# Splitting the packed edge counts with an integer mask and shift on the Vector engine, and the handshakes between ACT, DVE, Pool and PE around it

A Trainium2 kernel in raw Bass, reviewed for correctness before it was run.

## The reference

~~~python
import numpy as np
import jax
import jax.numpy as jnp
def _softmax(x, axis=-1):
    return jax.nn.softmax(x, axis=axis)
def _gelu(x):
    return jax.nn.gelu(x, approximate=True)
def _silu(x):
    return jax.nn.silu(x)
def _sigmoid(x):
    return jax.nn.sigmoid(x)
def _layernorm(x, axis=-1, eps=1e-05):
    m = jnp.mean(x, axis=axis, keepdims=True)
    v = jnp.var(x, axis=axis, keepdims=True)
    return (x - m) / jnp.sqrt(v + eps)
def _scatter_add(tgt, idx, src, axis=0):
    return tgt.at[idx].add(src)
def _segment_sum(src, seg, n):
    return jax.ops.segment_sum(src, seg, n)
kernel_name = 'mk_gnn_ffn_d1_gnn_r32_2cafde'
def setup_inputs(seed: int=0):
    np.random.seed(seed)
    _w = jnp.asarray
    def _rec_inputs():
        import jax
        import jax.numpy as jnp
        _gk = jax.random.key(seed)
        x = -6.415e-05 + 1 * jax.random.normal(jax.random.fold_in(_gk, 1), (625, 512), jnp.float32)
        src = jax.random.randint(jax.random.fold_in(_gk, 2), (10000,), 0, 625, jnp.int32)
        dst = jnp.minimum((625 * jax.random.uniform(jax.random.fold_in(_gk, 3), (10000,)) ** 2.0).astype(jnp.int32), 19999)
        _o = jnp.argsort(dst, stable=True)
        src = src[_o]
        dst = dst[_o]
        return (x, src, dst)
    x, src, dst = _rec_inputs()
    def _L0_gnn_setup():
        import jax, jax.numpy as jnp
        import numpy as np
        N = 625
        E_RAND = 4375
        D_IN = 512
        D_OUT = 512
        SLOPE = 0.2
        key = jax.random.key(seed)
        k1, k2, k3, k4 = jax.random.split(key, 4)
        nodes = jax.random.normal(k1, (N, D_IN), dtype=jnp.float32)
        ei = jax.random.randint(k2, (2, E_RAND), 0, N, dtype=jnp.int64)
        loops = jnp.arange(N, dtype=jnp.int64)
        edge_index = jnp.concatenate([ei, jnp.stack([loops, loops])], axis=1)
        W = jax.random.normal(k3, (D_IN, D_OUT), dtype=jnp.float32) * (1.0 / np.sqrt(D_IN))
        b_w = jnp.zeros((D_OUT,), dtype=jnp.float32)
        a = jax.random.normal(k4, (2 * D_OUT,), dtype=jnp.float32) * (1.0 / np.sqrt(2 * D_OUT))
        b_a = jnp.zeros((), dtype=jnp.float32)
        return {'nodes': nodes, 'edge_index': edge_index, 'W': W, 'b_w': b_w, 'a': a, 'b_a': b_a}
    _L0_gnn_all = _L0_gnn_setup()
    _L0_gnn_in = {k: v for k, v in _L0_gnn_all.items() if k in ('W', 'b_w', 'a', 'b_a')}
    del _L0_gnn_all
    def _L0_ffn_setup():
        import jax, jax.numpy as jnp
        import numpy as np
        DIM, DEPTH, MULT = (512, 3, 4)
        E = 2 ** DEPTH
        HID = MULT * DIM
        B, S = (4, 1024)
        def _leaf_probs(flat_x, rw, rb):
            n_tok = flat_x.shape[0]
            leaf = jnp.ones((n_tok, 1), dtype=flat_x.dtype)
            for d in range(DEPTH):
                off, n = (2 ** d - 1, 2 ** d)
                logits = flat_x @ rw[off:off + n].T + rb[off:off + n]
                p = jax.nn.sigmoid(logits)
                leaf = (leaf[:, :, None] * jnp.stack([1.0 - p, p], axis=2)).reshape(n_tok, 2 * n)
            return leaf
        key = jax.random.key(seed)
        ks = jax.random.split(key, 7)
        sd = 1.0 / np.sqrt(DIM)
        sh = 1.0 / np.sqrt(HID)
        return {'x': jax.random.normal(ks[0], (B, S, DIM), dtype=jnp.float32), 'rw': jax.random.normal(ks[1], (E - 1, DIM), dtype=jnp.float32) * sd, 'rb': jax.random.normal(ks[2], (E - 1,), dtype=jnp.float32) * sd, 'w1': jax.random.normal(ks[3], (E, DIM, HID), dtype=jnp.float32) * sd, 'b1': jax.random.normal(ks[4], (E, HID), dtype=jnp.float32) * sd, 'w2': jax.random.normal(ks[5], (E, HID, DIM), dtype=jnp.float32) * sh, 'b2': jax.random.normal(ks[6], (E, DIM), dtype=jnp.float32) * sh}
    _L0_ffn_all = _L0_ffn_setup()
    _L0_ffn_in = {k: v for k, v in _L0_ffn_all.items() if k in ('rw', 'rb', 'w1', 'b1', 'w2', 'b2')}
    del _L0_ffn_all
    return {'x': x, 'src': src, 'dst': dst, 'L0_gnn_W': _L0_gnn_in['W'], 'L0_gnn_b_w': _L0_gnn_in['b_w'], 'L0_gnn_a': _L0_gnn_in['a'], 'L0_gnn_b_a': _L0_gnn_in['b_a'], 'L0_ffn_rw': _L0_ffn_in['rw'], 'L0_ffn_rb': _L0_ffn_in['rb'], 'L0_ffn_w1': _L0_ffn_in['w1'], 'L0_ffn_b1': _L0_ffn_in['b1'], 'L0_ffn_w2': _L0_ffn_in['w2'], 'L0_ffn_b2': _L0_ffn_in['b2']}
def reference(x, src, dst, L0_gnn_W, L0_gnn_b_w, L0_gnn_a, L0_gnn_b_a, L0_ffn_rw, L0_ffn_rb, L0_ffn_w1, L0_ffn_b1, L0_ffn_w2, L0_ffn_b2):
    import jax
    import jax.numpy as jnp
    def _L0_gnn_ref(nodes, edge_index, W, b_w, a, b_a):
        import jax, jax.numpy as jnp
        import numpy as np
        N = 625
        E_RAND = 4375
        D_IN = 512
        D_OUT = 512
        SLOPE = 0.2
        h = nodes @ W + b_w
        src = edge_index[0]
        dst = edge_index[1]
        s_dst = h @ a[:D_OUT]
        s_src = h @ a[D_OUT:]
        e = jax.nn.leaky_relu(s_dst[dst] + s_src[src] + b_a, negative_slope=SLOPE)
        w = jnp.exp(e)
        denom = jax.ops.segment_sum(w, dst, num_segments=N)
        alpha = w / denom[dst]
        out = jax.ops.segment_sum(alpha[:, None] * h[src], dst, num_segments=N)
        return out
    def _L0_ffn_ref(x, rw, rb, w1, b1, w2, b2):
        import jax, jax.numpy as jnp
        import numpy as np
        DIM, DEPTH, MULT = (512, 3, 4)
        E = 2 ** DEPTH
        HID = MULT * DIM
        B, S = (4, 1024)
        def _leaf_probs(flat_x, rw, rb):
            n_tok = flat_x.shape[0]
            leaf = jnp.ones((n_tok, 1), dtype=flat_x.dtype)
            for d in range(DEPTH):
                off, n = (2 ** d - 1, 2 ** d)
                logits = flat_x @ rw[off:off + n].T + rb[off:off + n]
                p = jax.nn.sigmoid(logits)
                leaf = (leaf[:, :, None] * jnp.stack([1.0 - p, p], axis=2)).reshape(n_tok, 2 * n)
            return leaf
        b, s, dim = x.shape
        flat_x = x.reshape(b * s, dim)
        leaf_probs = _leaf_probs(flat_x, rw, rb)
        h = jnp.einsum('nd,edh->neh', flat_x, w1) + b1[None]
        h = jax.nn.gelu(h, approximate=False)
        y = jnp.einsum('neh,ehd->ned', h, w2) + b2[None]
        out = jnp.einsum('ned,ne->nd', y, leaf_probs)
        return out.reshape(b, s, dim)
    edge_index = jnp.stack([src, dst])
    x = x + _L0_gnn_ref(_layernorm(x, axis=-1), edge_index, L0_gnn_W, L0_gnn_b_w, L0_gnn_a, L0_gnn_b_a)
    x = x + _L0_ffn_ref(_layernorm(x, axis=-1)[None], L0_ffn_rw, L0_ffn_rb, L0_ffn_w1, L0_ffn_b1, L0_ffn_w2, L0_ffn_b2)[0]
    return x
_drawn_inputs = setup_inputs
def setup_inputs(seed=0):
    import zlib
    import numpy as np
    out = dict(_drawn_inputs(seed))
    spreads = {'L0_gnn_b_w': (0.0, 0.1)}
    factors = {'L0_ffn_rb': 8.0, 'L0_ffn_b1': 4.556, 'L0_ffn_b2': 6.472}
    for name, (base, spread) in spreads.items():
        noise = np.random.default_rng([zlib.crc32(name.encode()), seed]).standard_normal(out[name].shape)
        drawn = base * np.exp(spread * noise) if base else spread * noise
        out[name] = jnp.asarray(drawn.astype(out[name].dtype))
    for name, factor in factors.items():
        out[name] = (out[name] * factor).astype(out[name].dtype)
    return out
~~~

## The kernel before

This version passed the check below.

Parts that the change does not touch are left out, as marked.

~~~python
from contextlib import ExitStack
import concourse.bass as bass
from concourse import mybir
ALU = mybir.AluOpType
ACT = mybir.ActivationFunctionType
F32 = mybir.dt.float32
F32R = mybir.dt.float32r
F16 = mybir.dt.float16
I32 = mybir.dt.int32
P = 128
N = 625
TB = 125
NB = N // TB
D = 512
DK = D // P
E = 8
HID = 2048
HT = HID // P
CW = 512
CH = HID // CW
TC = CW // P
NP = N + 1
HALVES = ((0, 314), (314, 312))
ROUND_DOWN = 0.4375
UNITS = 2 * HT
PIECES = DK + TC
EPS = 1e-5
SLOPE = 0.2
FLT_MAX = 3.4028234663852886e38
EDGES = 10000
EC = EDGES // TB
LO_N = 313
OW = 314
SW = 626
FIELD = 4096.0
FIELD_BITS = 12
STEP = 4
OH_STEPS = 3
GROUPS = (7, 7, 6)
ACT_ROWS = (1, 1, 2, 2, 2, 1, 1, 0, 0) + (1,) * 10 + (0,)
WARM_UP = 9
CONSTS = 8
assert sum(GROUPS) * STEP == EC and max(GROUPS) * STEP * TB < FIELD
def gnn_ffn_kernel(nc, x, src, dst, w_gnn, b_w, a_vec, b_a, rw_t, rb, w1, b1_t, w2, b2, out):
    with ExitStack() as ctx:
        def sb(scope, name, shape, dt=F32):
            return scope.enter_context(nc.sbuf_tensor(name, shape, dt))
        def sem(name):
            return ctx.enter_context(nc.semaphore(name))
        y_ps = ctx.enter_context(nc.psum_tensor("y_ps", [P, NB, 512], F32))
        r_ps = ctx.enter_context(nc.psum_tensor("r_ps", [P, 3, 512], F32))
# ... lines 52 to 73 left out
        with ExitStack() as gnn:
            wg_raw = w_raw[0][:, 0:DK, :]
            count = sb(gnn, "count", [TB, NB, 2, OW], I32)
            hg_hi = sb(gnn, "hg_hi", [TB, NB, D], F32R)
            hg_lo = sb(gnn, "hg_lo", [TB, NB, D], F32R)
# ... lines 79 to 92 left out
            scratch = ex_sl[:, 0, 0:D]
            diag = ex_sl[:, 1, 0:N].rearrange("p (b n) -> p b n", b=NB)
            ones_f = sb(gnn, "ones_f", [TB, TB])
            iota_src = sb(gnn, "iota_src", [TB, SW], F16)
            edge_i = sb(gnn, "edge_i", [TB, 2, EC], I32)
            edge_f = sb(gnn, "edge_f", [TB, 2, EC])
            upper = sb(gnn, "upper", [TB, EC])
            dst_lo = sb(gnn, "dst_lo", [TB, EC])
            dst_val = sb(gnn, "dst_val", [TB, EC])
            dst_lo_neg = sb(gnn, "dst_lo_neg", [TB, EC])
            dst_val_neg = sb(gnn, "dst_val_neg", [TB, EC])
            distance = sb(gnn, "distance", [TB, 2, OW], F16)
            neg_mean = sb(gnn, "neg_mean", [TB, NB])
            shift = sb(gnn, "shift", [TB, NB])
            count_up = sb(gnn, "count_up", [TB, NB, OW], I32)
            count_dn = sb(gnn, "count_dn", [TB, NB, OW], I32)
            den = sb(gnn, "den", [TB, NB])
            den_safe = sb(gnn, "den_safe", [TB, NB])
            rden = sb(gnn, "rden", [TB, NB])
            with ExitStack() as early:
                wg_hi = sb(early, "wg_hi", [P, DK, D], F32R)
                wg_lo = sb(early, "wg_lo", [P, DK, D], F32R)
                oh_src = sb(early, "oh_src", [TB, OH_STEPS * STEP, SW], F16)
                oh_dst = sb(early, "oh_dst", [TB, OH_STEPS * STEP, OW], F16)
            with ExitStack() as late:
                attn_hi = sb(late, "attn_hi", [TB, NB, NP], F32R)
                attn_lo = sb(late, "attn_lo", [TB, NB, NP], F32R)
        w_raw.append(sb(ctx, "w_raw1", [P, PIECES, CW]))
        w_hi.append(sb(ctx, "w_hi1", [P, PIECES, CW], F32R))
# ... lines 122 to 137 left out
        dve_seq = sem("dve_seq")
        ve_ready = sem("ve_ready")
        rstd_ready = sem("rstd_ready")
        xn_ready = sem("xn_ready")
        tp_done = sem("tp_done")
        xt_hi_ready = sem("xt_hi_ready")
        xt_ready = sem("xt_ready")
        wg_hi_ready = sem("wg_hi_ready")
        wg_ready = sem("wg_ready")
        hg_done = sem("hg_done")
        oh_ready = sem("oh_ready")
        oh_far_ready = sem("oh_far_ready")
        distance_ready = sem("distance_ready")
        oh_used = sem("oh_used")
        count_up_ready = sem("count_up_ready")
        up_added = sem("up_added")
        dn_added = sem("dn_added")
        keys_ready = sem("keys_ready")
        counts_read = sem("counts_read")
        shift_ready = sem("shift_ready")
        hg_ready = sem("hg_ready")
        hg_hi_ready = sem("hg_hi_ready")
        hg_lo_ready = sem("hg_lo_ready")
        rb_ready = sem("rb_ready")
        tree_done = sem("tree_done")
        tree_read = sem("tree_read")
        cnt_done = sem("cnt_done")
        scores_ready = sem("scores_ready")
        diag_ready = sem("diag_ready")
        sbc_done = sem("sbc_done")
        sbc_copied = sem("sbc_copied")
        ex_max = sem("ex_max")
        ex_ready = sem("ex_ready")
# ... lines 171 to 235 left out
        def _(pool):
# ... lines 237 to 242 left out
            pool.memset(minus_half[:], -0.5).then_inc(consts_ready, 1)
            pool.memset(ones_f[:], 1.0).then_inc(consts_ready, 1)
            pool.memset(xt_hi[:, :, N:NP].bitcast(F32), 0.0).then_inc(consts_ready, 1)
            pool.memset(xt_lo[:, :, N:NP].bitcast(F32), 0.0).then_inc(consts_ready, 1)
            pool.memset(rwt[:], 0.0).then_inc(consts_ready, 1)
            pool.memset(e_neg_t[:, N:NP], 0.0).then_inc(consts_ready, 1)
            pool.memset(s_bc[:, N:NP], 0.0).then_inc(consts_ready, 1)
            pool.wait_ge(consts_ready, CONSTS)
            pool.wait_ge(ve_ready, 1)
            pool.tensor_tensor(rstd[:], var_eps[:], minus_half[:], ALU.pow).then_inc(rstd_ready, 1)
            for k in range(DK):
                pool.wait_ge(wg_hi_ready, k + 1)
                pool.tensor_tensor(wg_lo[:, k, :], wg_raw[:, k, :], wg_hi[:, k, :].bitcast(F32),
                                   ALU.subtract).then_inc(wg_ready, 1)
            for jb in range(NB):
                pool.wait_ge(count_up_ready, jb + 1)
                pool.tensor_copy(count[:, jb, 1, :], count_up[:, jb, :]).then_inc(up_added, 1)
            def weight_lo(*pieces):
                for m in pieces:
                    pool.wait_ge(w_hi_ready, m + 1)
                    pool.tensor_tensor(w_lo[0][:, m, :], w_raw[0][:, m, :], w_hi[0][:, m, :].bitcast(F32),
                                       ALU.subtract).then_inc(w_ready, 1)
            for b in range(NB):
                pool.wait_ge(hg_hi_ready, b + 1)
                pool.tensor_tensor(hg_lo[:, b, :], h[:, b % 2, :], hg_hi[:, b, :].bitcast(F32),
                                   ALU.subtract).then_inc(hg_lo_ready, 1)
                if b >= 1:
                    weight_lo(2 * b - 2, 2 * b - 1)
            pool.wait_ge(rt_hi_ready, 1)
            pool.tensor_tensor(rwt_lo[:], rwt[:], rwt_hi[:].bitcast(F32), ALU.subtract).then_inc(rt_ready, 1)
            for gr in (1, 2):
                for jb in range(NB):
                    pool.wait_ge(up_added, NB * (gr - 1) + jb + 1)
                    pool.wait_ge(count_up_ready, NB * gr + jb + 1)
                    pool.tensor_tensor(count[:, jb, 1, :], count[:, jb, 1, :], count_up[:, jb, :],
                                       ALU.add).then_inc(up_added, 1)
                    pool.wait_ge(counts_read, NB * gr + jb + 1)
                    if gr == 2:
                        pool.wait_ge(dn_added, jb + 1)
                    pool.tensor_tensor(count[:, jb, 0, :], count[:, jb, 0, :], count_dn[:, jb, :],
                                       ALU.add).then_inc(dn_added, 1)
            for b in range(NB):
                pool.wait_ge(ve_ready, 2 + b)
                pool.tensor_tensor(rstd[:, b:b + 1], var_eps[:, b:b + 1], minus_half[:, b:b + 1],
                                   ALU.pow).then_inc(rstd_ready, 1)
                if b < NB - 1:
                    pool.wait_ge(rstd_ready, 2 + b)
                    pool.tensor_tensor(shift[:, b:b + 1], neg_mean[:, b:b + 1], rstd[:, b:b + 1],
                                       ALU.mult).then_inc(shift_ready, 1)
        @block.scalar
        def _(act):
            def normalize(b):
                act.activation(xn[:, b, :], acc[:, b, :], ACT.Identity, bias=shift[:, b:b + 1],
                               scale=rstd[:, b:b + 1]).then_inc(xn_ready, 1)
            def transposed_hi(*blocks):
                for i in blocks:
                    b = i % NB
                    act.wait_ge(tp_done, i + 1)
                    act.activation(xt_hi[:, :, b * TB:(b + 1) * TB],
                                   r_ps[:, TP_BANK[i], 0:DK * TB].rearrange("p (k n) -> p k n", k=DK),
                                   ACT.Copy).then_inc(xt_hi_ready, 1)
            def far(*steps):
                for i in steps:
                    if i >= OH_STEPS:
                        act.wait_ge(oh_used, i - (OH_STEPS - 1))
                    for r in range(ACT_ROWS[i]):
                        n = sum(ACT_ROWS[:i]) + r
                        c = STEP - ACT_ROWS[i] + r
                        col = slice(STEP * i + c, STEP * i + c + 1)
                        if n >= 2:
                            act.wait_ge(oh_far_ready, n - 1)
                        act.activation(distance[:, n % 2, :], iota_src[:, 0:OW], ACT.Abs,
                                       bias=dst_lo_neg[:, col]).then_inc(distance_ready, 1)
                        act.wait_ge(distance_ready, n + 1)
                        act.activation(oh_dst[:, i % OH_STEPS * STEP + c, :], distance[:, n % 2, :], ACT.Relu,
                                       bias=dst_val[:, col], scale=dst_val_neg[:, col]).then_inc(oh_far_ready, 1)
            def upper_count(gr, jb):
                if jb < NB - 1:
                    act.wait_ge(cnt_done, (NB - 1) * gr + jb + 1)
                else:
                    act.wait_ge(oh_used, sum(GROUPS[:gr + 1]))
                if gr >= 1 and jb == 0:
                    act.wait_ge(counts_read, NB * gr)
                    act.wait_ge(up_added, NB * gr)
                act.activation(count_up[:, jb, :], y_ps[0:TB, jb, 0:OW], ACT.Copy, scale=1.0 / FIELD,
                               bias=-ROUND_DOWN).then_inc(count_up_ready, 1)
            def upper_counts(gr):
                for jb in range(NB):
                    upper_count(gr, jb)
            def attention_hi(jb):
                act.wait_ge(attn_ready, jb + 1)
                act.activation(attn_hi[:, jb, :], ex_lin[:, jb, :], ACT.Copy).then_inc(attn_hi_ready, 1)
            def weight_hi(*pieces):
                for m in pieces:
                    act.activation(w_hi[0][:, m, :], w_raw[0][:, m, :], ACT.Copy).then_inc(w_hi_ready, 1)
            def h_hi_part(b):
                act.wait_ge(hg_ready, b + 1)
                act.activation(hg_hi[:, b, :], h[:, b % 2, :], ACT.Copy).then_inc(hg_hi_ready, 1)
            def exponentials(jb):
                act.activation(ex_lin[:, jb, :], s_bc[:], ACT.Exp, bias=s_src_b[:, jb:jb + 1]).then_inc(ex_ready, 1)
                if jb >= 2:
                    act.wait_ge(ex_max, jb - 1)
                act.activation(ex_sl[:, jb % 2, :], s_bc[:], ACT.Exp, bias=s_src_s[:, jb:jb + 1],
                               scale=SLOPE).then_inc(ex_ready, 1)
            act.wait_ge(iota_ready, 1)
            act.wait_ge(keys_ready, 1)
            far(0, 1, 2, 3, 4, 5, 6)
            act.wait_ge(wg_in, 16)
            for k in range(DK):
                act.activation(wg_hi[:, k, :], wg_raw[:, k, :], ACT.Copy).then_inc(wg_hi_ready, 1)
            act.wait_ge(shift_ready, 1)
            for b in range(NB):
                normalize(b)
            transposed_hi(0, 1, 2)
            upper_counts(0)
            transposed_hi(3, 4)
            far(9, 10)
            act.wait_ge(w_in[0], 32)
            for b in range(NB):
                h_hi_part(b)
                if b >= 1:
                    weight_hi(2 * b - 2, 2 * b - 1)
                if b < NB - 1:
                    far(11 + b)
            act.wait_ge(ffn_vec_in, 48)
            act.activation(rwt_hi[:], rwt[:], ACT.Copy).then_inc(rt_hi_ready, 1)
            act.wait_ge(sbc_done, 1)
            act.wait_ge(consts_ready, CONSTS)
            act.activation(s_bc[:, 0:4 * TB], r_ps[0:TB, 1, 0:4 * TB], ACT.Copy).then_inc(sbc_copied, 1)
            act.activation(s_bc[:, 4 * TB:N], r_ps[0:TB, 2, 0:TB], ACT.Copy).then_inc(sbc_copied, 1)
            far(15)
            upper_counts(1)
            far(16)
            act.wait_ge(sbc_copied, 2)
            act.wait_ge(scores_ready, 1)
            exponentials(0)
            far(17)
            exponentials(1)
            far(18)
            for jb in range(2, NB):
                exponentials(jb)
            for jb in range(NB - 1):
                upper_count(2, jb)
            attention_hi(0)
            upper_count(2, NB - 1)
            for jb in range(1, NB):
                attention_hi(jb)
            for b in range(NB - 1):
                act.wait_ge(shift_ready, 2 + b)
                normalize(b)
                if 1 <= b <= 2:
                    transposed_hi(NB + b - 1)
                if b == 2:
                    transposed_hi(NB + 2)
            transposed_hi(NB + 3, NB + 4)
            act.wait_ge(rb_ready, 1)
            for hf, (n0, nw) in enumerate(HALVES):
                act.wait_ge(router_done, hf + 1)
                w = min(nw, N - n0)
                act.activation(e_neg_t[:, n0:n0 + w], y_ps[0:7, hf, 0:w], ACT.Exp, bias=rb_neg[:],
                               scale=-1.0).then_inc(e_neg_ready, 1)
            def expert(e, last):
                act.wait_ge(b1_ready, e + 1)
                for c in range(CH):
                    for t in range(TC):
                        j = TC * c + t
                        for hf, (n0, nw) in enumerate(HALVES):
# ... lines 410 to 413 left out
                            act.activation(g[:, j % 2, n0:n0 + nw], r_ps[:, u % 3, 0:nw], ACT.Gelu,
                                           bias=b1_now[:, j:j + 1]).then_inc(gelu_done, 1)
                        if last and c == CH - 1:
                            continue
                        for m in (2 * t, 2 * t + 1):
                            s = (c + 1) % 2
                            if m == 0:
                                act.wait_ge(w_in[s], e * (32 * CH // 2) + 32 * ((c + 1) // 2 + 1))
                            if c == CH - 1 and m == PIECES - 1:
                                act.wait_ge(gelu_done, e * UNITS + UNITS)
                            act.activation(w_hi[s][:, m, :], w_raw[s][:, m, :], ACT.Copy).then_inc(w_hi_ready, 1)
                if not last:
                    act.activation(b1_now[:], b1_sb[:, bass.ds(e * HT + HT, HT)], ACT.Copy).then_inc(b1_ready, 1)
            act.activation(b1_now[:], b1_sb[:, 0:HT], ACT.Copy).then_inc(b1_ready, 1)
            with act.Fori(0, E - 1) as e:
                expert(e, False)
            expert(E - 1, True)
        @block.vector
        def _(dve):
# ... lines 433 to 446 left out
                                  xt_hi[:, :, b * TB:(b + 1) * TB].bitcast(F32), ALU.subtract).then_inc(xt_ready, 1)
            def one_hot_step(i):
                if i >= OH_STEPS:
                    dve.wait_ge(oh_used, i - (OH_STEPS - 1))
                for c in range(STEP):
                    s = i % OH_STEPS * STEP + c
                    col = slice(i * STEP + c, i * STEP + c + 1)
                    one_hot = dve.tensor_scalar(oh_src[:, s, :], iota_src[:], edge_f[:, 0, col], None, ALU.is_equal)
                    if c >= STEP - ACT_ROWS[i]:
                        one_hot.then_inc(oh_ready, 1)
                        continue
                    dve.tensor_scalar(oh_dst[:, s, :], iota_src[:, 0:OW], dst_lo[:, col], dst_val[:, col],
                                      ALU.is_equal, ALU.mult).then_inc(oh_ready, 1)
            def lower_count(gr, jb):
                dve.wait_ge(count_up_ready, NB * gr + jb + 1)
                low = count[:, jb, 0, :] if gr == 0 else count_dn[:, jb, :]
                dve.scalar_tensor_tensor(low, count_up[:, jb, :], -FIELD, y_ps[0:TB, jb, 0:OW],
                                         ALU.mult, ALU.add).then_inc(counts_read, 1)
            def scores(b):
                dve.wait_ge(hg_done, b + 1)
                if b >= 2:
                    dve.wait_ge(hg_lo_ready, b - 1)
                dve.tensor_tensor(h[:, b % 2, :], r_ps[0:TB, (b + 2) % 3, :], bw_bc, ALU.add).then_inc(hg_ready, 1)
                dve.wait_ge(hg_ready, b + 1)
                for s, half in ((s_dst, 0), (s_src, 1)):
                    dve.tensor_tensor_reduce(out=scratch, in0=h[:, b % 2, :], in1=a_bc[:, half, :], scale=1.0,
                                             scalar=0.0, op0=ALU.mult, op1=ALU.add,
                                             accum_out=s[:, b:b + 1]).then_inc(dve_seq, 1)
                    dve.wait_ge(dve_seq, landed())
            def exp_max(jb):
                dve.wait_ge(ex_ready, 2 * jb + 2)
                dve.tensor_tensor(ex_lin[:, jb, :], ex_lin[:, jb, :], ex_sl[:, jb % 2, :], ALU.max).then_inc(ex_max, 1)
            dve.wait_ge(edges_in, 32)
            dve.tensor_copy(edge_f[:], edge_i[:]).then_inc(dve_seq, 1)
            dve.wait_ge(dve_seq, landed())
            dve.tensor_scalar(upper[:], edge_f[:, 1, :], float(LO_N), None, ALU.is_ge).then_inc(dve_seq, 1)
            dve.wait_ge(dve_seq, landed())
            dve.scalar_tensor_tensor(dst_lo[:], upper[:], -float(LO_N), edge_f[:, 1, :], ALU.mult,
                                     ALU.add).then_inc(dve_seq, 1)
            landed()
            dve.tensor_scalar(dst_val[:], upper[:], FIELD - 1.0, 1.0, ALU.mult, ALU.add).then_inc(dve_seq, 1)
            landed()
            dve.wait_ge(dve_seq, seq[0])
            dve.tensor_scalar(dst_lo_neg[:], dst_lo[:], -1.0, None, ALU.mult)
            dve.tensor_scalar(dst_val_neg[:], dst_val[:], -1.0, None, ALU.mult).then_inc(keys_ready, 1)
            dve.wait_ge(iota_ready, 1)
            one_hot_step(0)
# ... lines 494 to 500 left out
            dve.wait_ge(dve_seq, seq[0])
            for b in range(NB):
                dve.bn_aggr(moments[:, b, :], stats[:, b, :]).then_inc(dve_seq, 1)
                landed()
            dve.wait_ge(dve_seq, seq[0])
            dve.tensor_scalar(var_eps[:], moments[:, :, 1], EPS, None, ALU.add).then_inc(ve_ready, 1)
            one_hot_step(5)
            dve.wait_ge(rstd_ready, 1)
            dve.scalar_tensor_tensor(shift[:], moments[:, :, 0], -1.0, rstd[:], ALU.mult, ALU.mult).then_inc(shift_ready, 1)
            one_hot_step(6)
            one_hot_step(7)
            one_hot_step(8)
            for b in range(3):
                transposed_lo(b)
            for jb in range(NB):
                lower_count(0, jb)
            transposed_lo(3)
            transposed_lo(4)
            dve.wait_ge(vec_in, 64)
            one_hot_step(9)
            for b in range(NB):
                scores(b)
                if b < NB - 1:
                    one_hot_step(10 + b)
            for b in range(NB):
                dve.tensor_scalar(diag[:, b, :], ident[0:TB, 0:TB], s_dst[:, b:b + 1], None,
                                  ALU.mult).then_inc(diag_ready, 1)
            dve.tensor_scalar(s_src_b[:], s_src[:], ba_bc[:, 0:1], None, ALU.add).then_inc(dve_seq, 1)
            dve.wait_ge(dve_seq, landed())
            dve.tensor_scalar(s_src_s[:], s_src_b[:], SLOPE, None, ALU.mult).then_inc(scores_ready, 1)
            one_hot_step(14)
            one_hot_step(15)
            for jb in range(NB):
                lower_count(1, jb)
            one_hot_step(16)
            one_hot_step(17)
            exp_max(0)
            one_hot_step(18)
            exp_max(1)
            one_hot_step(19)
            for jb in range(2, NB):
                exp_max(jb)
            def weights(jb):
                dve.wait_ge(up_added, 2 * NB + jb + 1)
                dve.wait_ge(dn_added, NB + jb + 1)
                w = ex_lin[:, jb, :].rearrange("p (f n) -> p f n", f=2)
                dve.scalar_tensor_tensor(w, w, FLT_MAX, count[:, jb, :, 0:LO_N], ALU.min, ALU.mult).then_inc(attn_ready, 1)
            def weights_lo(jb):
                dve.wait_ge(attn_hi_ready, jb + 1)
                dve.tensor_tensor(attn_lo[:, jb, :], ex_lin[:, jb, :], attn_hi[:, jb, :].bitcast(F32),
                                  ALU.subtract).then_inc(attn_lo_ready, 1)
            dve.wait_ge(dn_added, NB)
            lower_count(2, 0)
            for jb in range(NB):
                if jb + 1 < NB:
                    lower_count(2, jb + 1)
                if jb == 1:
                    dve.wait_ge(oh_used, sum(GROUPS))
                if jb >= 1:
                    weights_lo(jb - 1)
                weights(jb)
            weights_lo(NB - 1)
            dve.wait_ge(ffn_vec_in, 48)
            dve.tensor_scalar(rb_neg[:], rb_col[:], -1.0, None, ALU.mult).then_inc(rb_ready, 1)
            def second_layernorm(b):
                dve.wait_ge(agg_done, b + 1)
                dve.scalar_tensor_tensor(acc[:, b, :], y_ps[0:TB, b, :], rden[:, b:b + 1], acc[:, b, :],
                                         ALU.mult, ALU.add).then_inc(y_added, 1)
                dve.wait_ge(y_added, b + 1)
                layernorm_stats(b)
                if b < NB - 1:
                    dve.tensor_scalar(neg_mean[:, b:b + 1], moments[:, b, 0:1], -1.0, None, ALU.mult)
                dve.tensor_scalar(var_eps[:, b:b + 1], moments[:, b, 1:2], EPS, None, ALU.add).then_inc(ve_ready, 1)
            def denominators(first, last):
                blocks = slice(first, last)
                dve.wait_ge(den_read, last)
                dve.scalar_tensor_tensor(den_safe[:, blocks], den[:, blocks], 0.0, den[:, blocks],
                                         ALU.is_equal, ALU.add).then_inc(dve_seq, 1)
                dve.wait_ge(dve_seq, landed())
                dve.reciprocal(rden[:, blocks], den_safe[:, blocks]).then_inc(dve_seq, 1)
# ... lines 581 to 587 left out
            dve.wait_ge(den_done, NB)
            for ib in (3, 4):
                dve.tensor_copy(den[:, ib:ib + 1], r_ps[0:TB, 0, 2 * ib:2 * ib + 1]).then_inc(den_read, 1)
            denominators(3, NB)
            second_layernorm(3)
# ... lines 593 to 597 left out
            dve.tensor_scalar(xn[:, NB - 1, :], acc[:, NB - 1, :], moments[:, NB - 1, 0:1], rstd[:, NB - 1:NB],
                              ALU.subtract, ALU.mult).then_inc(xn_ready, 1)
            transposed_lo(NB + 4)
            def leaf_probabilities():
                dve.wait_ge(tree_done, 1)
                dve.tensor_scalar(one_plus[:], y_ps[0:TB, 2, 0:8 * NB].rearrange("p (b n) -> p b n", b=NB)[:, :, 0:7], 1.0,
                                  None, ALU.add).then_inc(tree_read, 1)
                dve.wait_ge(tree_read, 1)
                dve.reciprocal(prob[:, :, :, 1], one_plus[:]).then_inc(dve_seq, 1)
                dve.wait_ge(dve_seq, landed())
                dve.tensor_scalar(prob[:, :, :, 0], prob[:, :, :, 1], -1.0, 1.0, ALU.mult, ALU.add).then_inc(dve_seq, 1)
                dve.wait_ge(dve_seq, landed())
                for m in range(4):
                    dve.tensor_tensor(pair[:, :, m], prob[:, :, 0, m // 2], prob[:, :, 1 + m // 2, m % 2],
                                      ALU.mult).then_inc(dve_seq, 1)
                    landed()
                dve.wait_ge(dve_seq, seq[0])
                for n in range(E):
                    dve.tensor_tensor(leaf[:, :, n], pair[:, :, n // 2], prob[:, :, 3 + n // 2, n % 2],
                                      ALU.mult).then_inc(dve_seq, 1)
                    landed()
                dve.wait_ge(dve_seq, seq[0])
            def expert(e, first, last):
                for c in range(CH):
                    for t in range(TC):
                        j = TC * c + t
                        for hf, (n0, nw) in enumerate(HALVES):
                            u = 2 * j + hf
                            cols = slice(n0, n0 + nw)
                            dve.wait_ge(gelu_done, e * UNITS + u + 1)
                            if hf == 0 and j >= 2:
                                dve.wait_ge(l2_done, e * (HT - 1) + j - 1)
                            dve.tensor_copy(h_hi[:, j % 2, cols], g[:, j % 2, cols]).then_inc(h_hi_ready, 1)
                            dve.wait_ge(h_hi_ready, e * UNITS + u + 1)
                            dve.tensor_tensor(h_lo[:, j % 2, cols], g[:, j % 2, cols],
                                              h_hi[:, j % 2, cols].bitcast(F32), ALU.subtract).then_inc(h_ready, 1)
                        if first and j == 0:
                            leaf_probabilities()
                        if 2 <= j < 2 + NB:
# ... lines 637 to 640 left out
                            dve.scalar_tensor_tensor(acc[:, b, :], b2_bc[:, bass.ds(e, 1), :].rearrange("p e d -> p (e d)"),
                                                     leaf[:, b, bass.ds(e, 1)], acc[:, b, :],
                                                     ALU.mult, ALU.add).then_inc(b2_added, 1)
                        if last and c == CH - 1:
                            continue
                        for m in (2 * t, 2 * t + 1):
# ... lines 647 to 651 left out
                for b in range(NB):
                    dve.wait_ge(y_done, e * NB + b + 1)
                    dve.scalar_tensor_tensor(acc[:, b, :], y_ps[0:TB, b, :], leaf[:, b, bass.ds(e, 1)], acc[:, b, :],
                                             ALU.mult, ALU.add).then_inc(y_added, 1)
            expert(0, True, False)
            with dve.Fori(1, E - 1) as e:
# ... lines 658 to 660 left out
        def _(pe):
# ... lines 662 to 672 left out
            def count_chunk(i, c, jb, start=False, stop=False):
                s = i % OH_STEPS * STEP + c
                return pe.matmul(y_ps[0:TB, jb, 0:OW], oh_src[:, s, jb * TB:(jb + 1) * TB], oh_dst[:, s, :],
                                 start=start, stop=stop)
            def count_first_step():
                for c in range(STEP):
                    pe.wait_ge(oh_ready, c + 1)
                    if c == STEP - ACT_ROWS[0]:
                        pe.wait_ge(oh_far_ready, ACT_ROWS[0])
                    for jb in range(NB):
                        m = count_chunk(0, c, jb, start=c == 0)
                m.then_inc(oh_used, 1)
            def count_steps(*steps, gr, first=False, last=False):
                i = steps[-1]
                pe.wait_ge(oh_ready, (i + 1) * STEP)
                pe.wait_ge(oh_far_ready, sum(ACT_ROWS[:i + 1]))
                for jb in range(NB):
                    if gr >= 1 and first:
                        pe.wait_ge(counts_read, NB * (gr - 1) + jb + 1)
                    for i in steps:
                        for c in range(STEP):
                            m = count_chunk(i, c, jb, start=first and c == 0, stop=last and i == steps[-1] and c == STEP - 1)
                    if last and jb < NB - 1:
                        m.then_inc(cnt_done, 1)
                m.then_inc(oh_used, len(steps))
            def hidden_graph(b):
                if b == 0:
                    pe.wait_ge(wg_ready, DK)
                if b < 3:
                    pe.wait_ge(xt_ready, b + 3)
                else:
                    pe.wait_ge(hg_ready, b - 2)
                for k in range(DK):
# ... lines 706 to 714 left out
            for i in range(1, 6):
                count_steps(i, gr=0)
            for b in range(3):
                transpose_block(b)
            count_steps(6, gr=0, last=True)
            for b in (3, 4):
                pe.wait_ge(xt_ready, b - 2)
                transpose_block(b)
            for b in range(NB):
                hidden_graph(b)
                count_steps(7 + b, gr=1, first=b == 0)
            count_steps(12, gr=1)
            pe.wait_ge(hg_ready, NB - 1)
            for b in range(NB):
# ... lines 729 to 731 left out
            m.then_inc(sbc_done, 1)
            count_steps(13, gr=1, last=True)
            count_steps(14, gr=2, first=True)
            for i in range(15, 18):
                count_steps(i, gr=2)
            count_steps(18, 19, gr=2, last=True)
            def attend(ib, jb, parts):
                cols = slice(ib * TB, (ib + 1) * TB)
                if 0 in parts:
                    pe.matmul(y_ps[0:TB, ib, :], attn_hi[:, jb, cols], hg_hi[:, jb, :], start=jb == 0, stop=False)
                    m = pe.matmul(y_ps[0:TB, ib, :], attn_hi[:, jb, cols], hg_lo[:, jb, :], start=False, stop=False)
                if 1 in parts:
                    m = pe.matmul(y_ps[0:TB, ib, :], attn_lo[:, jb, cols], hg_hi[:, jb, :], start=False,
                                  stop=jb == NB - 1)
                return m
            def denominator(ib, jb, out_ap):
                return pe.matmul(out_ap, ex_lin[:, jb, ib * TB:(ib + 1) * TB], ones_f[:, 0:2],
                                 start=jb == 0, stop=jb == NB - 1)
            pe.wait_ge(hg_lo_ready, NB)
            pe.wait_ge(sbc_copied, 2)
            for jb in range(NB):
                pe.wait_ge(attn_ready, jb + 1)
                for ib in range(3):
                    m = denominator(ib, jb, r_ps[0:TB, ib, 0:2])
                    if jb == NB - 1:
                        m.then_inc(den_done, 1)
                pe.wait_ge(attn_hi_ready, jb + 1)
                for ib in range(3):
                    pe.wait_ge(counts_read, 2 * NB + ib + 1)
                    attend(ib, jb, (0,))
                pe.wait_ge(attn_lo_ready, jb + 1)
                for ib in range(3):
                    m = attend(ib, jb, (1,))
                    if jb == NB - 1:
                        m.then_inc(agg_done, 1)
            pe.wait_ge(den_read, 3)
            for ib in (3, 4):
                for jb in range(NB):
                    m = denominator(ib, jb, r_ps[0:TB, 0, 2 * ib:2 * ib + 2])
                m.then_inc(den_done, 1)
            pe.wait_ge(counts_read, 3 * NB)
            for jb in range(NB):
                m = attend(3, jb, (0, 1))
            m.then_inc(agg_done, 1)
            transpose_block(NB)
            transpose_block(NB + 1)
            for jb in range(NB):
                if jb == 3:
                    pe.wait_ge(den_read, NB)
                    transpose_block(NB + 2)
                m = attend(4, jb, (0, 1))
            m.then_inc(agg_done, 1)
            def router(hf):
                n0, nw = HALVES[hf]
                pe.wait_ge(y_added, hf + 1)
                for k in range(DK):
                    cols = slice(n0, n0 + nw)
                    m = product(y_ps[:, hf, 0:nw], (rwt_hi[:, k, :], rwt_lo[:, k, :]),
                                (xt_hi[:, k, cols], xt_lo[:, k, cols]), k == 0, k == DK - 1)
                m.then_inc(router_done, 1)
            pe.wait_ge(xt_ready, NB + 1)
            transpose_block(NB + 3)
            def tree():
                pe.wait_ge(y_added, 3)
                pe.wait_ge(e_neg_ready, 2)
                for b in range(NB):
                    m = pe.transpose(y_ps[0:TB, 2, 8 * b:8 * b + 7], e_neg_t[:, b * TB:(b + 1) * TB], ident[0:7, 0:7])
                m.then_inc(tree_done, 1)
            def hidden(e, j, halves=(0, 1)):
# ... lines 801 to 814 left out
            def output(e, j):
# ... lines 816 to 821 left out
                for b in range(NB):
                    cols = slice(b * TB, (b + 1) * TB)
                    m = product(y_ps[0:TB, b, :], (h_hi[:, j % 2, cols], h_lo[:, j % 2, cols]),
                                (w_hi[s][:, DK + t, :], w_lo[s][:, DK + t, :]), j == 0, j == HT - 1)
                    if j == HT - 1:
# ... lines 827 to 850 left out
TP_BANK = (0, 1, 2, 0, 1, 1, 2, 0, 1, 2)
def kernel(x, src, dst, L0_gnn_W, L0_gnn_b_w, L0_gnn_a, L0_gnn_b_a, L0_ffn_rw, L0_ffn_rb, L0_ffn_w1, L0_ffn_b1,
# ... lines 853 to 866 left out
    for name, value in ins.items():
        value = np.ascontiguousarray(value)
        arrays[f"in_{name}"] = value
        args[name] = nc.dram_tensor(f"in_{name}", value.shape, mybir.dt.from_np(value.dtype), kind="ExternalInput").ap()
    args["out"] = nc.dram_tensor("out_x", (N, D), F32, kind="ExternalOutput").ap()
# ... lines 872 to 875 left out
~~~

## The change

Each PSUM count word holds a lower count plus 4096 times an upper count. The change has ScalarE copy the word unchanged into an int32 tile `packed`, so the PSUM bank is free after a single read. VectorE then takes the low field with `bitwise_and` and the high field with `logical_shift_right`, replacing the scale, bias and rounding trick. Group 0 is unpacked straight into `count`, so Pool no longer copies it and only adds groups 1 and 2.

~~~diff
--- before.py
+++ after.py
@@ -20,9 +20,8 @@
 CH = HID // CW
 TC = CW // P
 NP = N + 1
 HALVES = ((0, 314), (314, 312))
-ROUND_DOWN = 0.4375
 UNITS = 2 * HT
 PIECES = DK + TC
 EPS = 1e-5
 SLOPE = 0.2
@@ -103,9 +102,9 @@
             dst_val_neg = sb(gnn, "dst_val_neg", [TB, EC])
             distance = sb(gnn, "distance", [TB, 2, OW], F16)
             neg_mean = sb(gnn, "neg_mean", [TB, NB])
             shift = sb(gnn, "shift", [TB, NB])
-            count_up = sb(gnn, "count_up", [TB, NB, OW], I32)
+            packed = sb(gnn, "packed", [TB, NB, OW], I32)
             count_dn = sb(gnn, "count_dn", [TB, NB, OW], I32)
             den = sb(gnn, "den", [TB, NB])
             den_safe = sb(gnn, "den_safe", [TB, NB])
             rden = sb(gnn, "rden", [TB, NB])
@@ -148,13 +147,14 @@
         oh_ready = sem("oh_ready")
         oh_far_ready = sem("oh_far_ready")
         distance_ready = sem("distance_ready")
         oh_used = sem("oh_used")
-        count_up_ready = sem("count_up_ready")
+        up_ready = sem("up_ready")
+        dn_ready = sem("dn_ready")
         up_added = sem("up_added")
         dn_added = sem("dn_added")
         keys_ready = sem("keys_ready")
-        counts_read = sem("counts_read")
+        packed_ready = sem("packed_ready")
         shift_ready = sem("shift_ready")
         hg_ready = sem("hg_ready")
         hg_hi_ready = sem("hg_hi_ready")
         hg_lo_ready = sem("hg_lo_ready")
@@ -253,11 +253,8 @@
             for k in range(DK):
                 pool.wait_ge(wg_hi_ready, k + 1)
                 pool.tensor_tensor(wg_lo[:, k, :], wg_raw[:, k, :], wg_hi[:, k, :].bitcast(F32),
                                    ALU.subtract).then_inc(wg_ready, 1)
-            for jb in range(NB):
-                pool.wait_ge(count_up_ready, jb + 1)
-                pool.tensor_copy(count[:, jb, 1, :], count_up[:, jb, :]).then_inc(up_added, 1)
             def weight_lo(*pieces):
                 for m in pieces:
                     pool.wait_ge(w_hi_ready, m + 1)
                     pool.tensor_tensor(w_lo[0][:, m, :], w_raw[0][:, m, :], w_hi[0][:, m, :].bitcast(F32),
@@ -271,15 +268,15 @@
             pool.wait_ge(rt_hi_ready, 1)
             pool.tensor_tensor(rwt_lo[:], rwt[:], rwt_hi[:].bitcast(F32), ALU.subtract).then_inc(rt_ready, 1)
             for gr in (1, 2):
                 for jb in range(NB):
-                    pool.wait_ge(up_added, NB * (gr - 1) + jb + 1)
-                    pool.wait_ge(count_up_ready, NB * gr + jb + 1)
-                    pool.tensor_tensor(count[:, jb, 1, :], count[:, jb, 1, :], count_up[:, jb, :],
+                    pool.wait_ge(up_ready, NB * gr + jb + 1)
+                    if gr == 2:
+                        pool.wait_ge(up_added, jb + 1)
+                        pool.wait_ge(dn_added, jb + 1)
+                    pool.tensor_tensor(count[:, jb, 1, :], count[:, jb, 1, :], packed[:, jb, :],
                                        ALU.add).then_inc(up_added, 1)
-                    pool.wait_ge(counts_read, NB * gr + jb + 1)
-                    if gr == 2:
-                        pool.wait_ge(dn_added, jb + 1)
+                    pool.wait_ge(dn_ready, NB * gr + jb + 1)
                     pool.tensor_tensor(count[:, jb, 0, :], count[:, jb, 0, :], count_dn[:, jb, :],
                                        ALU.add).then_inc(dn_added, 1)
             for b in range(NB):
                 pool.wait_ge(ve_ready, 2 + b)
@@ -315,21 +312,19 @@
                                        bias=dst_lo_neg[:, col]).then_inc(distance_ready, 1)
                         act.wait_ge(distance_ready, n + 1)
                         act.activation(oh_dst[:, i % OH_STEPS * STEP + c, :], distance[:, n % 2, :], ACT.Relu,
                                        bias=dst_val[:, col], scale=dst_val_neg[:, col]).then_inc(oh_far_ready, 1)
-            def upper_count(gr, jb):
+            def take_counts(gr, jb):
                 if jb < NB - 1:
                     act.wait_ge(cnt_done, (NB - 1) * gr + jb + 1)
                 else:
                     act.wait_ge(oh_used, sum(GROUPS[:gr + 1]))
-                if gr >= 1 and jb == 0:
-                    act.wait_ge(counts_read, NB * gr)
-                    act.wait_ge(up_added, NB * gr)
-                act.activation(count_up[:, jb, :], y_ps[0:TB, jb, 0:OW], ACT.Copy, scale=1.0 / FIELD,
-                               bias=-ROUND_DOWN).then_inc(count_up_ready, 1)
-            def upper_counts(gr):
-                for jb in range(NB):
-                    upper_count(gr, jb)
+                if jb == 0 and gr == 1:
+                    act.wait_ge(up_ready, NB)
+                    act.wait_ge(dn_ready, NB)
+                if jb == 0 and gr == 2:
+                    act.wait_ge(up_added, NB)
+                act.activation(packed[:, jb, :], y_ps[0:TB, jb, 0:OW], ACT.Copy).then_inc(packed_ready, 1)
             def attention_hi(jb):
                 act.wait_ge(attn_ready, jb + 1)
                 act.activation(attn_hi[:, jb, :], ex_lin[:, jb, :], ACT.Copy).then_inc(attn_hi_ready, 1)
             def weight_hi(*pieces):
@@ -353,9 +348,10 @@
             act.wait_ge(shift_ready, 1)
             for b in range(NB):
                 normalize(b)
             transposed_hi(0, 1, 2)
-            upper_counts(0)
+            for jb in range(NB):
+                take_counts(0, jb)
             transposed_hi(3, 4)
             far(9, 10)
             act.wait_ge(w_in[0], 32)
             for b in range(NB):
@@ -370,9 +366,10 @@
             act.wait_ge(consts_ready, CONSTS)
             act.activation(s_bc[:, 0:4 * TB], r_ps[0:TB, 1, 0:4 * TB], ACT.Copy).then_inc(sbc_copied, 1)
             act.activation(s_bc[:, 4 * TB:N], r_ps[0:TB, 2, 0:TB], ACT.Copy).then_inc(sbc_copied, 1)
             far(15)
-            upper_counts(1)
+            for jb in range(NB):
+                take_counts(1, jb)
             far(16)
             act.wait_ge(sbc_copied, 2)
             act.wait_ge(scores_ready, 1)
             exponentials(0)
@@ -381,11 +378,11 @@
             far(18)
             for jb in range(2, NB):
                 exponentials(jb)
             for jb in range(NB - 1):
-                upper_count(2, jb)
+                take_counts(2, jb)
             attention_hi(0)
-            upper_count(2, NB - 1)
+            take_counts(2, NB - 1)
             for jb in range(1, NB):
                 attention_hi(jb)
             for b in range(NB - 1):
                 act.wait_ge(shift_ready, 2 + b)
@@ -457,12 +454,20 @@
                         continue
                     dve.tensor_scalar(oh_dst[:, s, :], iota_src[:, 0:OW], dst_lo[:, col], dst_val[:, col],
                                       ALU.is_equal, ALU.mult).then_inc(oh_ready, 1)
             def lower_count(gr, jb):
-                dve.wait_ge(count_up_ready, NB * gr + jb + 1)
+                dve.wait_ge(packed_ready, NB * gr + jb + 1)
                 low = count[:, jb, 0, :] if gr == 0 else count_dn[:, jb, :]
-                dve.scalar_tensor_tensor(low, count_up[:, jb, :], -FIELD, y_ps[0:TB, jb, 0:OW],
-                                         ALU.mult, ALU.add).then_inc(counts_read, 1)
+                dve.tensor_scalar(low, packed[:, jb, :], int(FIELD) - 1, None, ALU.bitwise_and).then_inc(dn_ready, 1)
+            def upper_count(gr, jb):
+                up = count[:, jb, 1, :] if gr == 0 else packed[:, jb, :]
+                dve.wait_ge(dn_ready, NB * gr + jb + 1)
+                dve.tensor_scalar(up, packed[:, jb, :], FIELD_BITS, None, ALU.logical_shift_right).then_inc(up_ready, 1)
+            def unpack(gr):
+                for jb in range(NB):
+                    lower_count(gr, jb)
+                for jb in range(NB):
+                    upper_count(gr, jb)
             def scores(b):
                 dve.wait_ge(hg_done, b + 1)
                 if b >= 2:
                     dve.wait_ge(hg_lo_ready, b - 1)
@@ -511,10 +516,9 @@
             one_hot_step(7)
             one_hot_step(8)
             for b in range(3):
                 transposed_lo(b)
-            for jb in range(NB):
-                lower_count(0, jb)
+            unpack(0)
             transposed_lo(3)
             transposed_lo(4)
             dve.wait_ge(vec_in, 64)
             one_hot_step(9)
@@ -529,10 +533,9 @@
             dve.wait_ge(dve_seq, landed())
             dve.tensor_scalar(s_src_s[:], s_src_b[:], SLOPE, None, ALU.mult).then_inc(scores_ready, 1)
             one_hot_step(14)
             one_hot_step(15)
-            for jb in range(NB):
-                lower_count(1, jb)
+            unpack(1)
             one_hot_step(16)
             one_hot_step(17)
             exp_max(0)
             one_hot_step(18)
@@ -550,15 +553,18 @@
                 dve.tensor_tensor(attn_lo[:, jb, :], ex_lin[:, jb, :], attn_hi[:, jb, :].bitcast(F32),
                                   ALU.subtract).then_inc(attn_lo_ready, 1)
             dve.wait_ge(dn_added, NB)
             lower_count(2, 0)
+            upper_count(2, 0)
             for jb in range(NB):
                 if jb + 1 < NB:
                     lower_count(2, jb + 1)
                 if jb == 1:
                     dve.wait_ge(oh_used, sum(GROUPS))
                 if jb >= 1:
                     weights_lo(jb - 1)
+                if jb + 1 < NB:
+                    upper_count(2, jb + 1)
                 weights(jb)
             weights_lo(NB - 1)
             dve.wait_ge(ffn_vec_in, 48)
             dve.tensor_scalar(rb_neg[:], rb_col[:], -1.0, None, ALU.mult).then_inc(rb_ready, 1)
@@ -687,9 +693,9 @@
                 pe.wait_ge(oh_ready, (i + 1) * STEP)
                 pe.wait_ge(oh_far_ready, sum(ACT_ROWS[:i + 1]))
                 for jb in range(NB):
                     if gr >= 1 and first:
-                        pe.wait_ge(counts_read, NB * (gr - 1) + jb + 1)
+                        pe.wait_ge(packed_ready, NB * (gr - 1) + jb + 1)
                     for i in steps:
                         for c in range(STEP):
                             m = count_chunk(i, c, jb, start=first and c == 0, stop=last and i == steps[-1] and c == STEP - 1)
                     if last and jb < NB - 1:
@@ -756,9 +762,9 @@
                     if jb == NB - 1:
                         m.then_inc(den_done, 1)
                 pe.wait_ge(attn_hi_ready, jb + 1)
                 for ib in range(3):
-                    pe.wait_ge(counts_read, 2 * NB + ib + 1)
+                    pe.wait_ge(packed_ready, 2 * NB + ib + 1)
                     attend(ib, jb, (0,))
                 pe.wait_ge(attn_lo_ready, jb + 1)
                 for ib in range(3):
                     m = attend(ib, jb, (1,))
@@ -768,9 +774,9 @@
             for ib in (3, 4):
                 for jb in range(NB):
                     m = denominator(ib, jb, r_ps[0:TB, 0, 2 * ib:2 * ib + 2])
                 m.then_inc(den_done, 1)
-            pe.wait_ge(counts_read, 3 * NB)
+            pe.wait_ge(packed_ready, 3 * NB)
             for jb in range(NB):
                 m = attend(3, jb, (0, 1))
             m.then_inc(agg_done, 1)
             transpose_block(NB)
~~~

## The check

The check is the build for the chip, then a run in the instruction-level simulator with its race detector on. The run must end, and the outputs must be finite and agree with the reference within bounds. The ways it can end:

A. it passes
B. a data race: two accesses to the same memory (SBUF, PSUM or DRAM) that nothing orders, a PSUM bank conflict among them
C. a semaphore race: a wait that different increments can meet, or an increment or clear that is not ordered with a wait and can change what the wait sees
D. deadlock or hang: instructions wait on each other for ever, whether the build finds the cycle, the simulator stops, or the run times out
E. NaN or inf turns up in an output or on the way
F. wrong values: finite, but they differ from the reference by more than the check allows
G. a read of memory that was never written or still holds another tile's data, or an access out of bounds
H. the build refuses the kernel: no space, an operand or instruction that the hardware rules do not allow, or a check of the builder such as low-precision accumulation
I. the chip stops the program with an error

## The review, before the run

**Numerics.** `dst_val` is 1 or 4096, and a group holds at most 7·4·125 = 3500 edges. The sum is at most 3500·4096 ≈ 14.3M, below 2^24, so it is exact in fp32 and in the int32 copy. Mask 4095 and shift 12 recover both fields. The Trainium skill's page on DVE scalar operands and raw-bit mode says AND and logical shifts are exact on the 32-bit lane and that an immediate is a raw pattern. All operands are int32. The small remaining risk is the builder's handling of the integer immediate.

**PSUM `y_ps`.** ACT is now the only reader of the counts.
- It waits for `cnt_done`, or for `oh_used` on block 4.
- PE restarts bank `jb` after `pe.wait_ge(packed_ready, NB * (gr - 1) + jb + 1)`.
- The attention matmuls wait for `2 * NB + ib + 1` and `3 * NB`; `packed_ready` reaches 15.

These are ordered.

**`packed`.**
- Group 1 overwrites it after `up_ready >= 5` and `dn_ready >= 5`, so both DVE reads of group 0 are done.
- The in-place shift waits for `dn_ready`, which orders it after the mask of the same block.
- Group 2 overwrites it after `up_added >= 5`, meaning Pool's five reads of group 1. Pool waited for `up_ready` first, so the DVE shifts are done too.

These are ordered.

**`count_dn`.** It is rewritten in group 2 only after `dve.wait_ge(dn_added, NB)`. Safe.

**`count`.** DVE writes group 0. Pool's group 1 adds wait for `up_ready` and `dn_ready` at `NB + jb + 1`, which cover group 0. Pool's group 2 adds also wait for its own earlier adds through `up_added` and `dn_added >= jb + 1`. No race.

**Increments against waits.**
- `packed_ready`, `dn_ready` and `up_ready` each reach 15; their highest waits are 15, 15 and 15.
- `dn_added` reaches 10, from groups 1 and 2. Its highest wait is `NB + jb + 1` = 10.
- `up_added` used to reach 15: five `tensor_copy` instructions on Pool for group 0, then five adds in each of groups 1 and 2. The change deletes the copies (`pool.tensor_copy(count[:, jb, 1, :], count_up[:, jb, :])`), and group 0 now signals `up_ready` instead. Only `for gr in (1, 2)` still increments `up_added`, so its final value is 10.

**Least trusted place: `weights(jb)`.** No hunk touches it. It still says `dve.wait_ge(up_added, 2 * NB + jb + 1)`, which is 11 for block 0 and 15 for block 4. No instruction can bring `up_added` past 10. With the copies gone, the matching threshold is `NB + jb + 1`, as in the `dn_added` line below it.

**Trace to that point.**
- DVE runs `unpack(0)`, `unpack(1)`, then `lower_count(2, 0)`, `upper_count(2, 0)`, `lower_count(2, 1)` and `upper_count(2, 1)`. All their waits can be met.
- DVE then enters `weights(0)` and needs `up_added >= 11`.
- Pool has done group 1 (5) and blocks 0 and 1 of group 2, so the value is 7. Its next wait is `up_ready >= 13`, which only the stopped DVE can give.
- ACT finishes `take_counts(2, 0..3)` and stops in `attention_hi(0)` on `attn_ready >= 1`, which `weights(0)` would raise.
- PE stops at `pe.wait_ge(attn_ready, jb + 1)`.

Even if DVE kept feeding Pool, the total would be 10, so no timing rescues the wait.

**Could something fail earlier?** The accesses before this point are ordered as above. Each new semaphore has one incrementing engine. Tile shapes and SBUF space are unchanged, because `packed` takes the place of `count_up`. A build refusal of the bitwise instructions is the only real rival.

Chances: A 2%, B 2%, C 1%, D 91%, E 0%, F 1%, G 0%, H 3%, I 0%.

Forecast: D

## The result

The version deadlocked.

~~~text
DeadlockException: Deadlock detected!
simulate(): machine quiescent with 29 timeline(s) still parked — deadlock:
  core 0 I-1137: parked on SemWait { wait: SyncWait { sync_type: semaphore, id: 128, ant_name: Some("up_added"), wait_mode: sem_ge_imm, wait_value: Some(11), wait_reg: None }, receive_overhead_ns: 11 }
  core 0 I-234: parked on SemWait { wait: SyncWait { sync_type: semaphore, id: 126, ant_name: Some("up_ready"), wait_mode: sem_ge_imm, wait_value: Some(13), wait_reg: None }, receive_overhead_ns: 8 }
  core 0 I-2664: parked on DeviceAcquire { device: Engine { engine: PE, component: WAIT_STAGE }, role: OTHER, parts: DeviceParts { mask: 65535, mode: 0 } }
  core 0 I-2664: parked on SemWait { wait: SyncWait { sync_type: semaphore, id: 146, ant_name: Some("attn_ready"), wait_mode: sem_ge_imm, wait_value: Some(1), wait_reg: None }, receive_overhead_ns: 29 }
  core 0 I-2665: parked on DeviceAcquire { device: Engine { engine: PE, component: WAIT_STAGE }, role: OTHER, parts: DeviceParts { mask: 65535, mode: 0 } }
  core 0 I-2666: parked on DeviceAcquire { device: Engine { engine: PE, component: WAIT_STAGE }, role: OTHER, parts: DeviceParts { mask: 65535, mode: 0 } }
  core 0 I-2668: parked on DeviceAcquire { device: Engine { engine: PE, component: WAIT_STAGE }, role: OTHER, parts: DeviceParts { mask: 65535, mode: 0 } }
  core 0 I-457: parked on SemWait { wait: SyncWait { sync_type: semaphore, id: 146, ant_name: Some("attn_ready"), wait_mode: sem_ge_imm, wait_value: Some(1), wait_reg: None }, receive_overhead_ns: 8 }
  core 0 I-459: parked on DeviceAcquire { device: Engine { engine: Activation, component: WAIT_STAGE }, role: OTHER, parts: DeviceParts { mask: 65535, mode: 0 } }
  core 0 I-461: parked on DeviceAcquire { device: Engine { engine: Activation, component: WAIT_STAGE }, role: OTHER, parts: DeviceParts { mask: 65535, mode: 0 } }
  core 0 I-463: parked on DeviceAcquire { device: Engine { engine: Activation, component: WAIT_STAGE }, role: OTHER, parts: DeviceParts { mask: 65535, mode: 0 } }
  core 0 I-465: parked on DeviceAcquire { device: Engine { engine: Activation, component: WAIT_STAGE }, role: OTHER, parts: DeviceParts { mask: 65535, mode: 0 } }
  core 0 I-467: parked on DeviceAcquire { device: Engine { engine: Activation, component: WAIT_STAGE }, role: OTHER, parts: DeviceParts { mask: 65535, mode: 0 } }
  core 0 I-469: parked on DeviceAcquire { device: Engine { engine: Activation, component: WAIT_STAGE }, role: OTHER, parts: DeviceParts { mask: 65535, mode: 0 } }
[cut]
~~~

## The repair

A later version passed the same check. Against the failing version:

~~~diff
--- before.py
+++ after.py
@@ -538,19 +538,19 @@
             one_hot_step(16)
             one_hot_step(17)
             exp_max(0)
             one_hot_step(18)
             exp_max(1)
             one_hot_step(19)
             for jb in range(2, NB):
                 exp_max(jb)
             def weights(jb):
-                dve.wait_ge(up_added, 2 * NB + jb + 1)
+                dve.wait_ge(up_added, NB + jb + 1)
                 dve.wait_ge(dn_added, NB + jb + 1)
                 w = ex_lin[:, jb, :].rearrange("p (f n) -> p f n", f=2)
                 dve.scalar_tensor_tensor(w, w, FLT_MAX, count[:, jb, :, 0:LO_N], ALU.min, ALU.mult).then_inc(attn_ready, 1)
             def weights_lo(jb):
                 dve.wait_ge(attn_hi_ready, jb + 1)
                 dve.tensor_tensor(attn_lo[:, jb, :], ex_lin[:, jb, :], attn_hi[:, jb, :].bitcast(F32),
                                   ALU.subtract).then_inc(attn_lo_ready, 1)
             dve.wait_ge(dn_added, NB)
             lower_count(2, 0)
~~~

## Why

**The fault.** `weights(jb)` still asks for a semaphore total that the changed kernel cannot produce:

`dve.wait_ge(up_added, 2 * NB + jb + 1)`

Before the change, Pool raised `up_added` 15 times. Five raises came from the group 0 copies (`pool.tensor_copy(count[:, jb, 1, :], count_up[:, jb, :])`), and five from the adds of each of groups 1 and 2. The first group 2 add was therefore the eleventh, and 11 was the right threshold for block 0.

The change deletes the copies. VectorE now writes group 0 straight into `count` and signals `up_ready`. Only the loop `for gr in (1, 2)` still raises `up_added`, so its final value is 10. The waits in `weights` still run from 11 to 15.

**Order of events.**
1. DVE passes `dve.wait_ge(dn_added, NB)`, which shows that Pool has finished group 1. `up_added` is 5.
2. DVE runs `lower_count(2, 0)` and `upper_count(2, 0)`, then in trip `jb == 0` `lower_count(2, 1)` and `upper_count(2, 1)`. This brings `up_ready` and `dn_ready` to 12.
3. DVE enters `weights(0)` and waits for `up_added` at 11. No other wait on `up_added` in the printed code has that value.
4. Pool adds blocks 0 and 1 of group 2, so `up_added` is 7. At block 2 it waits for `up_ready` at 2·5 + 2 + 1 = 13. The raise it needs is in `upper_count(2, 2)`, which stands after `weights(0)` on DVE.
5. ACT, in `attention_hi(0)`, and PE, at the first trip of its attention loop, both wait for `attn_ready` at 1. That raise is at the end of `weights(0)`.

These are the four semaphore waits in the printed part of the message: `up_added` 11, `up_ready` 13, and `attn_ready` 1 twice. The visible `DeviceAcquire` lines on PE and Activation are instructions waiting to acquire those engines' wait stages.

DVE and Pool do wait on each other at the stop, but that cycle is not the root. If DVE had fed Pool all of group 2 first, `up_added` would have stopped at 10, still short of 11. Moving instructions alone would not have helped.

**The repair.** One line changes, to `dve.wait_ge(up_added, NB + jb + 1)`. The waits become 6 to 10:
- Block 0 needs the five group 1 adds and the first group 2 add, which is exactly the last write of `count[:, 0, 1, :]`.
- Pool can reach that add with `up_ready` and `dn_ready` at 11, both raised before `weights(0)`.
- Block 4 needs 10, the final value.

The same form already stood in the next line, `dve.wait_ge(dn_added, NB + jb + 1)`. Group 0 had no raise of `dn_added` before the change either.

This cures the fault. Each wait still covers the last add that `weights` depends on, so no ordering is given up, and the later version passed the same check with its race detector on.

The mask, the shift, the ACT copy into `packed` and the PE waits on `packed_ready` are unchanged in the repair. They play no part in the fault.

**Not settled.** The log does not print the semaphore values, so 7 at the stop is counted from the code. The printed log is cut before all 29 parked timelines are listed.

## On a chip

The same stop is to be expected on a chip, because the wait asks for 11 and the code raises `up_added` only ten times, whatever the timing. The Trainium skill's page on debugging hangs lists unsatisfiable semaphore waits as a cause of kernel hangs, which end in an execution timeout. Not run on a chip.

## The review in hindsight

The forecast was right, and so was the cause. The deciding step was to recount every raise of `up_added` after the deletion of the Pool copies and set the total, 10, against all its waits, including the one in `weights(jb)` that no hunk touches.

The trace also gave the stop as the tool reports it: DVE on `up_added` at 11, Pool on `up_ready` at 13, ACT and PE on `attn_ready` at 1. The added remark that the total would be 10 even if DVE kept feeding Pool separates a short count from a mere ordering cycle, and the one-line repair, which changes the threshold and moves no instruction, agrees with it.

The rival it kept open, a build refusal of the integer mask and shift, did not occur: the run got as far as the group 2 unpacking. The later version, with those instructions unchanged, passed on values too.

## What to carry to other kernels

When a change deletes an instruction that raises a semaphore, or moves its work to an engine that raises another one, recount the semaphore's final value and compare it with every remaining wait, including those outside the edited lines. Cumulative thresholds such as `2 * NB + jb + 1` carry the number of earlier phases in them, so dropping one phase's raises shifts every later threshold. If the largest wait exceeds the sum of all the increments that can run, no schedule can satisfy it. A sibling semaphore with the same phases, here `dn_added`, is a quick check on the right form.
